# Splitting the second half's inverse-transform residual add across ScalarE, GpSimd and VectorE

A Trainium2 kernel in raw Bass, reviewed for correctness before it was run.

## The reference

~~~python
import numpy as np
import jax
import jax.numpy as jnp
def _softmax(x, axis=-1):
    return jax.nn.softmax(x, axis=axis)
def _gelu(x):
    return jax.nn.gelu(x, approximate=True)
def _silu(x):
    return jax.nn.silu(x)
def _sigmoid(x):
    return jax.nn.sigmoid(x)
def _layernorm(x, axis=-1, eps=1e-05):
    m = jnp.mean(x, axis=axis, keepdims=True)
    v = jnp.var(x, axis=axis, keepdims=True)
    return (x - m) / jnp.sqrt(v + eps)
def _scatter_add(tgt, idx, src, axis=0):
    return tgt.at[idx].add(src)
def _segment_sum(src, seg, n):
    return jax.ops.segment_sum(src, seg, n)
kernel_name = 'mk_perceiver_d1_seqx_r2_d69334'
def setup_inputs(seed: int=0):
    np.random.seed(seed)
    _w = jnp.asarray
    def _rec_inputs():
        import jax
        import jax.numpy as jnp
        _rk = jax.random.key(seed)
        x = -0.0002928 + 1 * jax.random.normal(jax.random.fold_in(_rk, 1), (32, 32, 512), jnp.float32)
        _lenS = 32 - jax.random.randint(jax.random.fold_in(_rk, 7), (32,), 0, max(1, 32 // 4) + 1, jnp.int32)
        _lenS2 = 257 - jax.random.randint(jax.random.fold_in(_rk, 8), (32,), 0, max(1, 257 // 4) + 1, jnp.int32)
        _ctx_1024P = jax.random.normal(jax.random.fold_in(_rk, 11), (32, 16, 512), jnp.float32)
        _ctx_1024c = jax.random.dirichlet(jax.random.fold_in(_rk, 511), 0.3 * jnp.ones((16,), jnp.float32), (32, 257))
        _ctx_1024t = jnp.einsum('bsk,bkd->bsd', _ctx_1024c, _ctx_1024P)
        _ctx_1024t = _ctx_1024t * jax.lax.rsqrt(jnp.mean(jnp.square(_ctx_1024t)) + 1e-12) * 0.953939
        ctx_1024 = -1.39393e-06 + 0.999914 * (_ctx_1024t + 0.3 * jax.random.normal(jax.random.fold_in(_rk, 611), (32, 257, 512), jnp.float32))
        _validS = jnp.arange(32)[None, :] < _lenS[:, None]
        _validS2 = jnp.arange(257)[None, :] < _lenS2[:, None]
        _causal = jnp.tril(jnp.ones((32, 32), dtype=bool))
        mask_1x1xSxS2_ik0 = jnp.where(jnp.broadcast_to(_validS2[0:1, None, None, :], (1, 1, 32, 257)), 0, 1).astype(jnp.int32)
        return (x, ctx_1024, mask_1x1xSxS2_ik0)
    x, ctx_1024, mask_1x1xSxS2_ik0 = _rec_inputs()
    def _L0_xattn_setup():
        import jax, jax.numpy as jnp
        import numpy as np
        B, S, D, H = (2, 1024, 512, 16)
        DK = D // H
        key = jax.random.key(seed)
        ks = jax.random.split(key, 12)
        std = 1.0 / np.sqrt(D)
        inp = {'query': jax.random.normal(ks[0], (B, S, D), jnp.float32), 'key': jax.random.normal(ks[1], (B, S, D), jnp.float32), 'value': jax.random.normal(ks[2], (B, S, D), jnp.float32), 'mask': jnp.tril(jnp.ones((S, S), jnp.int32))[None, None, :, :], 'Wq': jax.random.normal(ks[3], (D, D), jnp.float32) * std, 'bq': jax.random.normal(ks[4], (D,), jnp.float32) * std, 'Wk': jax.random.normal(ks[5], (D, D), jnp.float32) * std, 'bk': jax.random.normal(ks[6], (D,), jnp.float32) * std, 'Wv': jax.random.normal(ks[7], (D, D), jnp.float32) * std, 'bv': jax.random.normal(ks[8], (D,), jnp.float32) * std, 'Wo': jax.random.normal(ks[9], (D, D), jnp.float32) * std, 'bo': jax.random.normal(ks[10], (D,), jnp.float32) * std}
        return inp
    _L0_xattn_all = _L0_xattn_setup()
    _L0_xattn_in = {k: v for k, v in _L0_xattn_all.items() if k in ('Wq', 'bq', 'Wk', 'bk', 'Wv', 'bv', 'Wo', 'bo')}
    del _L0_xattn_all
    def _L0_attn_setup():
        import jax, jax.numpy as jnp
        import numpy as np
        D = 512
        def _bind(a, b):
            return jnp.fft.irfft(jnp.fft.rfft(a, axis=-1) * jnp.fft.rfft(b, axis=-1), n=a.shape[-1], axis=-1)
        def _unbind(s, q):
            return jnp.fft.irfft(jnp.fft.rfft(s, axis=-1) * jnp.conj(jnp.fft.rfft(q, axis=-1)), n=q.shape[-1], axis=-1)
        key = jax.random.key(seed)
        ks = jax.random.split(key, 7)
        scale = 1.0 / np.sqrt(D)
        x = jax.random.normal(ks[0], (4, 2048, D), dtype=jnp.float32)
        Wq = jax.random.normal(ks[1], (D, D), dtype=jnp.float32) * scale
        Wk = jax.random.normal(ks[2], (D, D), dtype=jnp.float32) * scale
        Wv = jax.random.normal(ks[3], (D, D), dtype=jnp.float32) * scale
        bq = jnp.zeros((D,), jnp.float32)
        bk = jnp.zeros((D,), jnp.float32)
        bv = jnp.zeros((D,), jnp.float32)
        return {'x': x, 'Wq': Wq, 'bq': bq, 'Wk': Wk, 'bk': bk, 'Wv': Wv, 'bv': bv}
    _L0_attn_all = _L0_attn_setup()
    _L0_attn_in = {k: v for k, v in _L0_attn_all.items() if k in ('Wq', 'bq', 'Wk', 'bk', 'Wv', 'bv')}
    del _L0_attn_all
    def _L0_ffn_setup():
        import jax, jax.numpy as jnp
        import numpy as np
        D = 512
        H = 2048
        E = 8
        B, N = (2, 1024)
        key = jax.random.key(seed)
        ks = jax.random.split(key, 5)
        x = jax.random.normal(ks[0], (B, N, D), dtype=jnp.float32)
        W1 = jax.random.normal(ks[1], (E, D, H), dtype=jnp.float32) / np.sqrt(D)
        W2 = jax.random.normal(ks[2], (E, H, D), dtype=jnp.float32) / np.sqrt(H)
        Wg = jax.random.normal(ks[3], (D, E), dtype=jnp.float32) / np.sqrt(D)
        bg = jax.random.normal(ks[4], (E,), dtype=jnp.float32) * 0.01
        return {'x': x, 'W1': W1, 'W2': W2, 'Wg': Wg, 'bg': bg}
    _L0_ffn_all = _L0_ffn_setup()
    _L0_ffn_in = {k: v for k, v in _L0_ffn_all.items() if k in ('W1', 'W2', 'Wg', 'bg')}
    del _L0_ffn_all
    return {'x': x, 'ctx_1024': ctx_1024, 'mask_1x1xSxS2_ik0': mask_1x1xSxS2_ik0, 'L0_xattn_Wq': _L0_xattn_in['Wq'], 'L0_xattn_bq': _L0_xattn_in['bq'], 'L0_xattn_Wk': _L0_xattn_in['Wk'], 'L0_xattn_bk': _L0_xattn_in['bk'], 'L0_xattn_Wv': _L0_xattn_in['Wv'], 'L0_xattn_bv': _L0_xattn_in['bv'], 'L0_xattn_Wo': _L0_xattn_in['Wo'], 'L0_xattn_bo': _L0_xattn_in['bo'], 'L0_attn_Wq': _L0_attn_in['Wq'], 'L0_attn_bq': _L0_attn_in['bq'], 'L0_attn_Wk': _L0_attn_in['Wk'], 'L0_attn_bk': _L0_attn_in['bk'], 'L0_attn_Wv': _L0_attn_in['Wv'], 'L0_attn_bv': _L0_attn_in['bv'], 'L0_ffn_W1': _L0_ffn_in['W1'], 'L0_ffn_W2': _L0_ffn_in['W2'], 'L0_ffn_Wg': _L0_ffn_in['Wg'], 'L0_ffn_bg': _L0_ffn_in['bg']}
def reference(x, ctx_1024, mask_1x1xSxS2_ik0, L0_xattn_Wq, L0_xattn_bq, L0_xattn_Wk, L0_xattn_bk, L0_xattn_Wv, L0_xattn_bv, L0_xattn_Wo, L0_xattn_bo, L0_attn_Wq, L0_attn_bq, L0_attn_Wk, L0_attn_bk, L0_attn_Wv, L0_attn_bv, L0_ffn_W1, L0_ffn_W2, L0_ffn_Wg, L0_ffn_bg):
    import jax
    import jax.numpy as jnp
    def _L0_xattn_ref(query, key, value, mask, Wq, bq, Wk, bk, Wv, bv, Wo, bo):
        import jax, jax.numpy as jnp
        import numpy as np
        B, S, D, H = (2, 1024, 512, 16)
        DK = D // H
        b = query.shape[0]
        Q = query @ Wq.T + bq
        K = key @ Wk.T + bk
        V = value @ Wv.T + bv
        Q = Q.reshape(b, -1, H, DK).transpose(0, 2, 1, 3)
        K = K.reshape(b, -1, H, DK).transpose(0, 2, 1, 3)
        V = V.reshape(b, -1, H, DK).transpose(0, 2, 1, 3)
        scores = jnp.einsum('bhqd,bhkd->bhqk', Q, K) / jnp.sqrt(jnp.float32(DK))
        scores = jnp.where(mask == 0, -jnp.inf, scores)
        weights = jax.nn.softmax(scores, axis=-1)
        attn = jnp.einsum('bhqk,bhkd->bhqd', weights, V)
        attn = attn.transpose(0, 2, 1, 3).reshape(b, -1, D)
        return attn @ Wo.T + bo
    def _L0_attn_ref(x, Wq, bq, Wk, bk, Wv, bv):
        import jax, jax.numpy as jnp
        import numpy as np
        D = 512
        def _bind(a, b):
            return jnp.fft.irfft(jnp.fft.rfft(a, axis=-1) * jnp.fft.rfft(b, axis=-1), n=a.shape[-1], axis=-1)
        def _unbind(s, q):
            return jnp.fft.irfft(jnp.fft.rfft(s, axis=-1) * jnp.conj(jnp.fft.rfft(q, axis=-1)), n=q.shape[-1], axis=-1)
        q = jnp.einsum('bsd,de->bse', x, Wq) + bq
        k = jnp.einsum('bsd,de->bse', x, Wk) + bk
        v = jnp.einsum('bsd,de->bse', x, Wv) + bv
        x_k = _bind(k, v)
        s = jnp.sum(x_k, axis=1, keepdims=True)
        out = _unbind(s, q)
        return out
    def _L0_ffn_ref(x, W1, W2, Wg, bg):
        import jax, jax.numpy as jnp
        import numpy as np
        D = 512
        H = 2048
        E = 8
        B, N = (2, 1024)
        b, n, d = x.shape
        e = Wg.shape[1]
        xf = x.reshape(b * n, d)
        logits = xf @ Wg + bg
        one_hot = jax.nn.one_hot(jnp.argmax(logits, axis=-1), e, dtype=x.dtype)
        h = jax.nn.gelu(jnp.einsum('td,edh->eth', xf, W1), approximate=True)
        y = jnp.einsum('eth,ehd->etd', h, W2)
        out = jnp.einsum('etd,te->td', y, one_hot)
        return out.reshape(b, n, d)
    x = x + _L0_xattn_ref(_layernorm(x, axis=-1), ctx_1024, ctx_1024, mask_1x1xSxS2_ik0, L0_xattn_Wq, L0_xattn_bq, L0_xattn_Wk, L0_xattn_bk, L0_xattn_Wv, L0_xattn_bv, L0_xattn_Wo, L0_xattn_bo)
    x = x + _L0_attn_ref(_layernorm(x, axis=-1), L0_attn_Wq, L0_attn_bq, L0_attn_Wk, L0_attn_bk, L0_attn_Wv, L0_attn_bv)
    x = x + _L0_ffn_ref(_layernorm(x, axis=-1), L0_ffn_W1, L0_ffn_W2, L0_ffn_Wg, L0_ffn_bg)
    return x
_drawn_inputs = setup_inputs
def setup_inputs(seed=0):
    import zlib
    import numpy as np
    out = dict(_drawn_inputs(seed))
    spreads = {'L0_attn_bq': (0.0, 0.1), 'L0_attn_bk': (0.0, 0.1), 'L0_attn_bv': (0.0, 0.1)}
    factors = {'L0_xattn_bk': 64.0,
     'L0_ffn_W1': 57.772,
     'L0_ffn_W2': 48.014,
     'L0_ffn_Wg': 51.044,
     'L0_ffn_bg': 64.0}
    for name, (base, spread) in spreads.items():
        noise = np.random.default_rng([zlib.crc32(name.encode()), seed]).standard_normal(out[name].shape)
        drawn = base * np.exp(spread * noise) if base else spread * noise
        out[name] = jnp.asarray(drawn.astype(out[name].dtype))
    for name, factor in factors.items():
        out[name] = (out[name] * factor).astype(out[name].dtype)
    return out
~~~

## The kernel before

This version passed the check below.

Parts that the change does not touch are left out, as marked.

~~~python
from contextlib import ExitStack
from itertools import count
import concourse.bass as bass
from concourse import mybir
F32 = mybir.dt.float32
F16 = mybir.dt.float16
I32 = mybir.dt.int32
U32 = mybir.dt.uint32
ALU = mybir.AluOpType
ACT = mybir.ActivationFunctionType
AX_X = mybir.AxisListType.X
P = 128
B, S, D = 32, 32, 512
L = 257
H = 16
DK = D // H
KC = D // P
HC = P // DK
T = B * S
NT = T // P
PB = 2
STEPS = B // PB
BIAS_TILES = {3: (0, 1), 6: (2, 3), 9: (4, 5), 10: (6, 7)}
SUM_STEPS = {1: 0, 4: 1, 7: 2}
HALF_SUM_STEPS = {2: 0, 5: 1, 8: 2}
LAST_ROWS = 4 * PB * (D // P)
LM = 256
PAIRS = PB * KC
P_BLOCKS = 2 * KC * LM // P + 1
E, FF = 8, 2048
FC = FF // P
CAP = 160
CB = CAP - P
ROUNDS = -(-T // CAP)
PIECES = 8
NF = D // 2
HT = NT // 2
EPS = 1e-5
SX = 2.0 ** 8
SW = 2.0 ** 12
SK = 2.0 ** 6
SP_ = 2.0 ** 12
SF = 2.0 ** 8
SG = 2.0 ** 6
S2 = 2.0 ** 7
SH = 2.0 ** 3
NEG = -1e30
ISD = 1.0 / (float(DK) ** 0.5)
def perceiver_block(nc, i, out):
    ctx = ExitStack()
    with ctx:
        def sem(name):
            return ctx.enter_context(nc.semaphore(name))
        KB = 1024
        arena = ctx.enter_context(nc.sbuf_tensor("arena", [P, 204 * KB // 4], F32))
        banks = [ctx.enter_context(nc.psum_tensor(f"bank{n}", [P, 512], F32)) for n in range(8)]
        BA, BB, BC, BD, BE, BF, BG, BH = banks
        PROJ_BANKS = (BA, BB, BE)
        SCORE_BANKS = (BC, BD, BF, BH)
        HALF = P // 2
        TR_BANKS = (BF, BG, BH, BE)
        FIRST_PROJ = (BA, BB, BE, BC, BD, BA, BB, BC)
        Q_BANKS = (BA, BD, BB, BA, BB, BA, BB, BG)
        FOLD_BANKS = (BC, BA, BD, BB)
        H_BANKS = (BA, BB, BE, BF)
        FIRST_BANKS = (BG, BH, BA, BB)
# ... lines 67 to 177 left out
        W_HALF = 4 * KB
# ... lines 179 to 185 left out
        wt = [[[view(base + n * W_HALF // 2, [2, D], F16) for n in range(2)] for base in (a_at[k] + W_HALF, a_at[k])]
              for k in range(3)]
        xhat0 = view(wt_off, [NT, D], F32)
        q_f = [view(wt_off + 4 * W_HALF + n * 2 * KB, [D], F32) for n in range(2)]
        wk_stage, wv_stage = ctx_stage[1], wt_stage[2]
        wq = [view(a_at[2] + n * W_HALF, [KC, D], F16) for n in range(2)]
        wq_stage = view(p_off, [KC, D], F32)
        wo_stage = wt_sum
        xhat1 = view(q_off, [NT, D], F32)
        ln1T = [[view(wk_off + (half * 2 + n) * 4 * KB, [KC, D], F16) for n in range(2)] for half in range(2)]
        fa = Region(stage_off, 204 * KB)
        dft_off = fa.at
        dft = [fa.take([2, 2, NF], F16) for _ in range(2)]
        idft = fa.take([KC, NF], F32)
        wf_off = fa.at
        wf = [[fa.take([KC, D], F16) for _ in range(2)] for _ in range(3)]
        assert fa.at <= kT_off
        spec_off = fa.at
        spec = [[fa.take([KC, D], F32) for _ in range(2)] for _ in range(3)]
        after_spec = fa.at
        prod = view(dft_off, [2, D], F32)
        PW = KC * 512
        PIECE = 8 * KB
        e_stage = ([view((172 + 8 * n) * KB, [PW], F32) for n in range(4)]
                   + [view(q_off + n * PIECE, [PW], F32) for n in range(4)])
        assert q_off + 4 * PIECE <= wo_off
        def is_first(n):
            return isinstance(n, int) and n == 0
        def piece_stage(n, k):
            return k % 4 if is_first(n) else k
        def piece_landed(n, k):
            if is_first(n):
                return 16 * (k // 4) + 16
            return n * 16 + 32 if k < 4 else n * 16
        assert wo_off + 3 * PIECE <= dft_off and after_spec + PIECE <= 172 * KB
        piece_at = [wo_off, wo_off + PIECE, wo_off + 2 * PIECE, after_spec,
                    wf_off, wf_off + PIECE, wf_off + 2 * PIECE, dft_off]
        w_hl = [[view(at + n * PIECE // 2, [PW], F16) for n in range(2)] for at in piece_at]
        l2_f = xhat1
        l2_hl = [[view(wk_off + (half * 2 + n) * 4 * KB, [HT, D], F16) for n in range(2)] for half in range(2)]
        def l2_tile(n, t):
            return l2_hl[t // HT][n][:, t % HT]
        ea = Region(spec_off, after_spec)
        l2T = ea.take([NT, 2, KC, P], F16)
        hid_hl = [ea.take([FC, CAP], F16) for _ in range(2)]
        hid_f = [ea.take([2, CAP], F32) for _ in range(4)]
        xs = ea.take([2, KC, CAP], F16)
        x_rows = [ea.take([2 * D], F16), ea.take([2 * D], F16, parts=CB)]
        y_rows = [ea.take([D], F32), ea.take([P], F32)]
        x2_rows = [ea.take([D], F32), ea.take([P], F32)]
        names = """x_landed0 x_landed1 x_landed2 ident_landed consts_landed wq_landed first_landed0 first_landed1 first_landed2 first_landed3 wv_landed wo_landed0 wo_landed1 ctxl_landed bias_landed
        ctx_landed0 ctx_landed1 dft_landed idft_landed wt_landed0 wt_landed1 wt_landed2 ab_landed out_landed
        vlast_stored vl_landed last_zero last_f32 last_f16 p_last_ready pt_landed0 pt_landed1
        fill_ready first_hi first_lo bv_hi bv_lo k_bias_done ln_var ln_rstd ln_out tr_ps tr_hi tr_free w_hi w_lo bq_done q_ps q_f32 q_hi q_lo ctxl_split last_ps last_hi last_lo
        x_biased proj_ps proj_hi proj_free split_hi split_lo s_ps s_free s_max s_neg exp_done
        sums_sc recip_done p_hi p_lo q_ready vl_ready pe_waits pv_ps pv_hi pv_free att_copied
        wo_ps x1_done fold_ps fold_hi fold_free wt_sums wt_halves wt_rows ab_split abias_ps abias_done wt_hi wt_lo spec_ps spec_done
        products unbound irfft_ps x2_done chain_dve chain_pool pool_waits
        gate_landed l2_shift l2_normal x2_stored l2_stored x_rows_landed own_done xt_ps ids_ps wg_split l2_hi l2_lo lt_ps lt_done logits_ps onehot_done rank_ps count_ps routed
        e_landed0 e_landed1 e_landed2 e_landed3 e_landed4 e_landed5 e_landed6 e_landed7 e_hi e_lo perm_done first_ps xs_done h_ps gelu_done h_hi h_lo
        y_ps y_main y_head y_out ids_done rows_landed scattered ranks_moved""".split()
        s = {n: sem(n) for n in names}
        def proj_bank(n):
            return PROJ_BANKS[n % 3]
        pv_rows = BG[:].rearrange("p (c b h q) -> p c b h q", b=PB, c=KC, h=2)
        def mixing_of(st):
            k, n = divmod(st - 3, 3)
            return (k, n) if 0 <= k < 3 and n < 2 else None
        def from_zero(count):
            return max(count, 0) if isinstance(count, int) else count
        def lnT_tile(n, t):
            return lnT[n][:, :, t * P:(t + 1) * P]
        def ln1T_tile(n, t):
            return ln1T[t // HT][n][:, :, t % HT * P:(t % HT + 1) * P]
        def hl_passes(a, b):
            return ((a[0], b[0]), (a[0], b[1]), (a[1], b[0]))
        block = ctx.enter_context(nc.Block())
        @block.sync
        def _(sp):
# ... lines 265 to 267 left out
            sp.dma_start(wv_stage, i["wv_t"]).then_inc(s["wv_landed"], 16)
            sp.dma_start(x_tok[:, 0:2], i["x_t"][:, 0:2]).then_inc(s["x_landed0"], 16)
            sp.dma_start(x_tok[:, 2:HT], i["x_t"][:, 2:HT]).then_inc(s["x_landed1"], 16)
            sp.dma_start(ident, i["ident"]).then_inc(s["ident_landed"], 16)
            for src, dst in ((i["ident16"], ident16), (i["bq"], bq_col), (i["bk"], bk_col),
# ... lines 273 to 277 left out
            sp.dma_start(wq_stage, i["wq_t"]).then_inc(s["wq_landed"], 16)
            sp.dma_start(x_tok[:, HT:NT], i["x_t"][:, HT:NT]).then_inc(s["x_landed2"], 16)
            sp.dma_start(ctxl_stage, i["ctx_last"]).then_inc(s["ctxl_landed"], 16)
            sp.dma_start(ab_stage, i["ab"]).then_inc(s["ab_landed"], 16)
# ... lines 282 to 346 left out
            for half in range(2):
                sp.wait_ge(s["l2_lo"], half * HT + HT)
                for n in range(2):
                    sp.dma_start(l2_rows[half, n], l2_hl[half][n]).then_inc(s["l2_stored"], 16)
            sp.wait_ge(s["e_lo"], PIECES - 4)
            load_piece(0, 0, PIECES - 1)
            sp.wait_ge(s["x2_done"], NT)
            sp.dma_start(i["x2_dram"].rearrange("(t p) d -> p t d", p=P), x_tok).then_inc(s["x2_stored"], 16)
            for k in range(PIECES):
                if k < 4:
# ... lines 357 to 373 left out
        def _(pool):
            g = nc.gpsimd
            def power(n):
                ts = slice(LN_GROUPS[n][0], LN_GROUPS[n][-1] + 1)
                pool.wait_ge(s["ln_var"], n + 1)
                g.tensor_tensor(rstd[:, ts], var_eps[:, ts], minus_half[:, ts], ALU.pow).then_inc(s["ln_rstd"], 1)
            g.memset(minus_half, -0.5).then_inc(s["chain_pool"], 1)
            g.memset(vl_cur, 0.0).then_inc(s["last_zero"], 1)
            pool.wait_ge(s["chain_pool"], 1)
            def query_hi(n):
                pool.wait_ge(s["q_f32"], n + 1)
# ... lines 385 to 395 left out
            def last_keys(m, b):
                js = slice(b * KC, b * KC + KC)
                pool.wait_ge(s["recip_done"], m * 2 + (1 + b))
                pool.sem_inc(s["pool_waits"], 1)
                g.tensor_tensor(p_last_f[:, js], sm[:, js, LM], recip[:, js], ALU.mult).then_inc(s["last_f32"], 1)
                pool.wait_ge(s["last_f32"], m * 2 + (1 + b))
                pool.sem_inc(s["pool_waits"], 1)
                both = p_last_f[:, js].unsqueeze(1).broadcast_to((P, 2, KC))
                g.tensor_copy(p_last[b][:, :, 0, js], both).then_inc(s["last_f16"], 1)
                pool.wait_ge(s["last_f16"], m * 2 + (1 + b))
                pool.sem_inc(s["pool_waits"], 1)
                g.tensor_tensor(p_last[b][:, :, 1, js], both, p_last[b][:, :, 0, js], ALU.subtract
                                ).then_inc(s["p_last_ready"], 1)
            def queries_of(st):
                if not is_first(st):
                    pool.wait_ge(s["s_ps"], st * PAIRS)
                    pool.sem_inc(s["pool_waits"], 1)
                for n in range(2):
                    if is_first(st) and n == 1:
# ... lines 415 to 423 left out
            def last_values(m):
                if is_first(m):
                    pool.wait_ge(s["vl_landed"], 64)
                else:
                    pool.wait_ge(s["pv_ps"], m * 2)
                pool.sem_inc(s["pool_waits"], 1)
                g.tensor_tensor(vl_cur[0:LAST_ROWS],
                                vl_all[:, bass.ds(m, 1), :].broadcast_to((LAST_ROWS, PAIRS, P)),
                                diag.unsqueeze(2).broadcast_to((LAST_ROWS, PAIRS, P)), ALU.mult
                                ).then_inc(s["vl_ready"], 1)
            def attention_rows(m, last=False):
                if last:
                    pool.wait_ge(s["p_last_ready"], 2 * STEPS)
                else:
                    pool.wait_ge(s["vl_ready"], m + 2)
                pool.sem_inc(s["pool_waits"], 1)
                pool.wait_ge(s["pv_free"], m * 2 + 2)
                pool.sem_inc(s["pool_waits"], 1)
                for n in range(2):
                    for r in range(HC):
# ... lines 444 to 447 left out
                pool.wait_ge(s["att_copied"], m * (2 * HC) + 2 * HC)
                pool.sem_inc(s["pool_waits"], 1)
            def step(st, nxt=True):
                last_values(st)
# ... lines 452 to 466 left out
            query_hi(KC + 1)
            last_block_constants()
            pool.wait_ge(s["bv_lo"], 1)
            last_values(0)
            query_hi(KC + 2)
            last_keys(0, 0)
            last_keys(0, 1)
            query_hi(KC + 3)
            queries_of(1)
            step(1)
            with pool.Fori(1, STEPS // 2 - 1) as k:
                for par in range(2):
                    step(k * 2 + par)
            step(STEPS - 2)
            step(STEPS - 1, nxt=False)
            attention_rows(STEPS - 1, last=True)
            def l2_lo(t):
                pool.wait_ge(s["l2_hi"], t + 1)
                g.tensor_tensor(l2_tile(1, t), l2_f[:, t, :], l2_tile(0, t), ALU.subtract).then_inc(s["l2_lo"], 1)
            for n in range(2, 5):
                power(n)
            pool.wait_ge(s["unbound"], 4)
            for t in LN_GROUPS[4]:
                l2_lo(t)
            power(5)
            l2_lo(LN_GROUPS[5][0])
            l2_lo(LN_GROUPS[5][1])
            power(6)
            out_rows = (out.rearrange("b q d -> (b q) d"), out.rearrange("b q (j d) -> (b q j) d", d=P))
            x2_dram_rows = (i["x2_dram"], i["x2_dram"].rearrange("t (j d) -> (t j) d", d=P))
            row_ids, row_counts = (ids[0], quarter_ids), (T, T * KC)
            def scatter(n, e):
                for part in range(2):
                    pool.wait_ge(s["y_out" if part else "y_head"], n + 1)
                    pool.sem_inc(s["pool_waits"], 1)
                    g.indirect_dma_start(out=out_rows[part], out_offset=bass.IndirectOffsetOnAxis(
                                             ap=row_ids[part][:, e, 1:2].bitcast(U32), axis=0),
                                         in_=y_rows[part], in_offset=None, bounds_check=row_counts[part] - 1,
                                         oob_is_err=False
                                         ).then_inc(s["scattered"], 16)
            def gather_tokens(e):
                for part in range(2):
                    g.indirect_dma_start(out=x_rows[part], out_offset=None, in_=i["l2_dram"],
                                         in_offset=bass.IndirectOffsetOnAxis(ap=ids[part][:, e, 0:1].bitcast(U32), axis=0)
                                         ).then_inc(s["x_rows_landed"], 16)
            def expert(n, e):
                if e + 1 < E:
                    pool.wait_ge(s["xt_ps"], n)
                    pool.sem_inc(s["pool_waits"], 1)
                    gather_tokens(e + 1)
                if e > 0:
# ... lines 518 to 524 left out
            def round_(r, first=False):
                pool.wait_ge(s["ids_done"], r + 1)
                pool.sem_inc(s["pool_waits"], 1)
                if not first:
                    gather_tokens(0)
# ... lines 530 to 535 left out
            with pool.If(pool.value_load(more_rounds[0:1, 0:1], min_val=0, max_val=1) > 0):
                with pool.Fori(1, ROUNDS) as r:
                    pool.wait_ge(s["scattered"], r * (32 * E))
                    pool.sem_inc(s["pool_waits"], 1)
                    round_(r)
                pool.wait_ge(s["scattered"], 32 * E * ROUNDS)
            pool.wait_ge(s["scattered"], 32 * E)
        @block.scalar
        def _(act):
# ... lines 545 to 578 left out
            def first_step():
                for k in range(KC):
                    act.wait_ge(s[f"first_landed{k}"], 32)
                    hi(wk[0][:, k], wk_stage[:, k], SW).then_inc(s["first_hi"], 1)
                    hi(ctx_hl[0][0][:, k], ctx_stage[0][:, k], SX).then_inc(s["first_hi" if k < KC - 1 else "split_hi"], 1)
                weight_hi(wv, wv_stage, "wv_landed")
                for c in range(KC):
# ... lines 586 to 612 left out
                for rows in (B, 2 * B):
                    hi(vl_cur[rows:rows + 1].rearrange("p (b c) x -> p b c x", b=PB),
                       bv_stage[rows:rows + 1].unsqueeze(1).broadcast_to((1, PB, KC, P)), SX).then_inc(s["bv_hi"], 1)
                query(4)
                query(5)
# ... lines 618 to 629 left out
            def mixing_weights_rows(k):
                act.wait_ge(s["wt_halves"], 2 * k + 2)
                a.activation(wt_sum[0:1, 1], wt_b[k][0:1, 0], ACT.Copy)
                a.activation(wt_sum[0:1, 0], wt_b[k][0:1, 1], ACT.Copy).then_inc(s["wt_rows"], 1)
            def fold_hi(n):
                act.wait_ge(s["fold_ps"], n + 1)
# ... lines 636 to 694 left out
            def piece_hi(n, k):
                at = piece_stage(n, k)
                act.wait_ge(s[f"e_landed{at}"], piece_landed(n, k))
                hi(w_hl[k][0], e_stage[at], SG if k < 4 else S2).then_inc(s["e_hi"], 1)
            tokens_hi(ln1T_tile, NT, 0)
            act.wait_ge(s["abias_done"], 1)
            def l2_split(t):
                if t in LN_GROUPS[5]:
                    act.wait_ge(s["l2_normal"], t - HT + 1)
                else:
                    act.wait_ge(s["ln_out"], 2 * NT + (t + 1 if t < HT else t - 1))
                hi(l2_tile(0, t), l2_f[:, t, :], 1.0).then_inc(s["l2_hi"], 1)
            def gate_transpose_out(t):
                act.wait_ge(s["lt_ps"], t + 1)
                a.activation(l2T[:, t].rearrange("p h c x -> p (h c x)"), (BG, BH)[t % 2][:].bitcast(F16), ACT.Copy
                             ).then_inc(s["lt_done"], 1)
            for n, (m, c, half) in enumerate(SPEC_ORDER):
                if n == 6:
                    tokens_hi(ln1T_tile, NT, 1)
                act.wait_ge(s["spec_ps"], n + 1)
                a.activation(spec[m][half][:, c, :], (BC, BD)[n % 2][:], ACT.Identity,
                             bias=dft_bias[:, c, m:m + 1], scale=1.0 / (SX * SF)).then_inc(s["spec_done"], 1)
                if n in EARLY_PIECES:
                    piece_hi(0, EARLY_PIECES.index(n))
                if n == 18:
                    act.wait_ge(s["gate_landed"], 16 * 9)
                    hi(wg_hl[0], wg_stage, SG).then_inc(s["wg_split"], 1)
                if n == 20:
                    for t in range(HT):
                        l2_split(t)
            act.wait_ge(s["unbound"], 2)
            for t in range(HT):
                gate_transpose_out(t)
            act.wait_ge(s["l2_shift"], 1)
            for t in LN_GROUPS[5]:
                a.activation(l2_f[:, t, :], x_tok[:, t, :], ACT.Identity, bias=shift[:, t:t + 1],
                             scale=rstd[:, t:t + 1]).then_inc(s["l2_normal"], 1)
                l2_split(t)
            act.wait_ge(s["unbound"], 4)
            gate_transpose_out(HT)
            l2_split(HT + 2)
            gate_transpose_out(HT + 1)
            l2_split(HT + 3)
            gate_transpose_out(HT + 2)
            gate_transpose_out(HT + 3)
            for k in range(4, PIECES - 2):
                piece_hi(0, k)
            def expert(n, prev=True, nxt=True):
                for k in range(FC // 2):
                    act.wait_ge(s["h_ps"], n * 8 + k + 1)
                    act.wait_ge(s["h_lo"], from_zero(n * 8 + k - 3))
                    a.activation(hid_f[k % 4], H_BANKS[k % 4][:, 0:2 * CAP].rearrange("p (c x) -> p c x", c=2),
                                 ACT.Gelu_apprx_tanh, scale=1.0 / (SX * SG)).then_inc(s["gelu_done"], 1)
# ... lines 748 to 776 left out
        def _(dve):
# ... lines 778 to 781 left out
            def variances(ts, scale=1.0):
                for t in ts:
                    last = v.bn_aggr(mean_var[:, t, :], stats[:, t, :])
                last.then_inc(s["chain_dve"], 1)
                dve.wait_ge(s["chain_dve"], next(chain))
                v.tensor_scalar(var_eps[:, ts[0]:ts[-1] + 1], mean_var[:, ts[0]:ts[-1] + 1, 1], EPS, scale, ALU.add,
                                ALU.mult).then_inc(s["ln_var"], 1)
# ... lines 789 to 801 left out
            def token_stats(half):
# ... lines 803 to 805 left out
                last.then_inc(s["chain_dve"], 1)
                dve.wait_ge(s["chain_dve"], next(chain))
                variances(LN_GROUPS[half])
            def k_first(c):
# ... lines 810 to 820 left out
            def scores(st, j):
                bank = SCORE_BANKS[j % 4]
                dve.wait_ge(s["s_ps"], st * PAIRS + j + 1)
                v.scalar_tensor_tensor(sm[:, j, :], bank[:, 0:L], bank[:, L:L + 1], mask_bias,
                                       ALU.add, ALU.add).then_inc(s["s_free"], 1)
            def maxima(st, b):
                js = slice(b * KC, b * KC + KC)
# ... lines 828 to 845 left out
            def first_step():
                v.memset(fill, 1.0).then_inc(s["fill_ready"], 1)
                for k in range(KC):
# ... lines 849 to 854 left out
                    lo(ctx_hl[0][1][:, k], ctx_stage[0][:, k], SX, ctx_hl[0][0][:, k]
                       ).then_inc(s["first_lo" if k < KC - 1 else "split_lo"], 1)
                weight_lo(0, wv, wv_stage)
                for c in range(KC):
# ... lines 859 to 1007 left out
            def x1(t):
                dve.wait_ge(s["wo_ps"], t + 1)
                v.scalar_tensor_tensor(x_tok[:, t, :], (BE, BF, BA, BB)[t % 4][:], 1.0 / (SX * SW), x_tok[:, t, :],
                                       ALU.mult, ALU.add).then_inc(s["x1_done"], 1)
                dve.wait_ge(s["x1_done"], t + 1)
                return v.bn_stats(stats[:, t, :], x_tok[:, t, :])
# ... lines 1014 to 1016 left out
            last.then_inc(s["chain_dve"], 1)
            dve.wait_ge(s["chain_dve"], next(chain))
            variances(LN_GROUPS[2])
            x1(HT)
# ... lines 1021 to 1025 left out
            last.then_inc(s["chain_dve"], 1)
            dve.wait_ge(s["chain_dve"], next(chain))
            variances(LN_GROUPS[3])
            normalise(3, xhat1)
            def piece_lo(n, k):
                dve.wait_ge(s["e_hi"], n * 8 + k + 1)
                lo(w_hl[k][1], e_stage[piece_stage(n, k)], SG if k < 4 else S2, w_hl[k][0]).then_inc(s["e_lo"], 1)
            rr, ii, ri, ir = (bind_sums[:, n] for n in range(4))
            a1, a2, b2 = (lhs_bind[:, n] for n in range(3))
            def bind(half, parity):
# ... lines 1036 to 1039 left out
                dve.wait_ge(s["spec_done"], BIND_SPECTRA[half][parity])
                v.tensor_tensor(prod, k_, v_, ALU.mult).then_inc(s["products"], 1)
                dve.wait_ge(s["products"], done + 1)
                v.reduce_sum(bind_sums[:, 0:2, parity, bs], by_batch, AX_X).then_inc(s["products"], 1)
                dve.wait_ge(s["products"], done + 2)
                v.tensor_tensor(prod[:, 0], k_[:, 0], v_[:, 1], ALU.mult)
                v.tensor_tensor(prod[:, 1], k_[:, 1], v_[:, 0], ALU.mult).then_inc(s["products"], 1)
                dve.wait_ge(s["products"], done + 3)
                v.reduce_sum(bind_sums[:, 2:4, parity, bs], by_batch, AX_X).then_inc(s["products"], 1)
                dve.wait_ge(s["products"], done + 4)
                at = (slice(None), parity, bs)
                v.tensor_tensor(a1[at], rr[at], ii[at], ALU.subtract)
                v.tensor_tensor(a2[at], ri[at], ir[at], ALU.add)
                last = v.tensor_tensor(b2[at], ii[at], rr[at], ALU.subtract)
                if parity == 0:
                    last.then_inc(s["chain_dve"], 1)
                    dve.wait_ge(s["chain_dve"], next(chain))
                    at = (slice(0, 1), 0, bs)
                    v.tensor_copy(a1[at], rr[at])
                    v.tensor_copy(b2[at], ii[at])
                    last = v.memset(a2[at], 0.0)
                last.then_inc(s["chain_dve"], 1)
                dve.wait_ge(s["chain_dve"], next(chain))
            def unbind(half, parity):
                bs = slice(half * (B // 2), (half + 1) * (B // 2))
                def over_tokens(z):
                    return z[:, parity, bs].unsqueeze(2).broadcast_to((P, B // 2, S))
                def part(m, r):
                    return spec[m][half][:, 2 * parity + r].rearrange("p (b q) -> p b q", q=S)
                n = half * 2 + parity
                dve.wait_ge(s["spec_done"], UNBIND_SPECTRA[half][parity])
                for r, (c0, c1) in enumerate(((a1, a2), (a2, b2))):
                    v.tensor_tensor(part(1, r), part(0, 0), over_tokens(c0), ALU.mult)
                    v.tensor_tensor(prod[:, r].rearrange("p (b q) -> p b q", q=S), part(0, 1), over_tokens(c1), ALU.mult
                                    ).then_inc(s["products"], 1)
                for r in range(2):
                    dve.wait_ge(s["products"], UNBIND_PRODUCTS[half][parity] + 1 + r)
                    last = v.tensor_tensor(part(1, r), part(1, r), prod[:, r].rearrange("p (b q) -> p b q", q=S), ALU.add)
                last.then_inc(s["unbound"], 1)
                dve.wait_ge(s["unbound"], n + 1)
            def x2(t):
                bank = (BA, BB, BE, BF)[t % 4]
                even, odd = bank[:, 0:NF], bank[:, NF:D]
                both = x_tok[:, t, :].rearrange("p (h n) -> p h n", h=2)
                dve.wait_ge(s["irfft_ps"], t + 1)
                v.tensor_tensor(both, both, even.unsqueeze(1).broadcast_to((P, 2, NF)), ALU.add
                                ).then_inc(s["chain_dve"], 1)
                dve.wait_ge(s["chain_dve"], next(chain))
                v.tensor_tensor(both[:, 0], both[:, 0], odd, ALU.add)
                v.tensor_tensor(both[:, 1], both[:, 1], odd, ALU.subtract).then_inc(s["x2_done"], 1)
                dve.wait_ge(s["x2_done"], t + 1)
                return v.bn_stats(stats[:, t, :], x_tok[:, t, :])
            def l2_lo(t):
                dve.wait_ge(s["l2_hi"], t + 1)
                v.tensor_tensor(l2_tile(1, t), l2_f[:, t, :], l2_tile(0, t), ALU.subtract).then_inc(s["l2_lo"], 1)
            piece_lo(0, 0)
            bind(0, 0)
            tokens_lo(ln1T_tile, NT, range(HT, NT))
            unbind(0, 0)
            piece_lo(0, 1)
            bind(0, 1)
            unbind(0, 1)
            piece_lo(0, 2)
            bind(1, 0)
            for t in range(HT):
                last = x2(t)
            last.then_inc(s["chain_dve"], 1)
            dve.wait_ge(s["chain_dve"], next(chain))
            variances(LN_GROUPS[4], SX ** -2)
            dve.wait_ge(s["wg_split"], 1)
# ... lines 1110 to 1114 left out
            for n, (t, u) in ((5, LN_GROUPS[5]), (6, LN_GROUPS[6])):
                x2(t)
                x2(u).then_inc(s["chain_dve"], 1)
                dve.wait_ge(s["chain_dve"], next(chain))
                variances((t, u), SX ** -2)
                if n == 5:
# ... lines 1121 to 1123 left out
            normalise(6, l2_f)
            dve.wait_ge(s["l2_lo"], HT + 2)
            for t in LN_GROUPS[6]:
                l2_lo(t)
# ... lines 1128 to 1133 left out
            v.scalar_tensor_tensor(
                logits, BC[:, 0:NT * E].rearrange("p (t e) -> p t e", e=E), 1.0 / (SX * SG), by_tile(bg_bc),
                ALU.mult, ALU.add).then_inc(s["chain_dve"], 1)
            dve.wait_ge(s["chain_dve"], next(chain))
            v.reduce_max(top, logits, AX_X).then_inc(s["chain_dve"], 1)
            dve.wait_ge(s["chain_dve"], next(chain))
            v.tensor_tensor(is_max, logits, by_expert(top), ALU.is_equal).then_inc(s["chain_dve"], 1)
            dve.wait_ge(s["chain_dve"], next(chain))
            v.tensor_tensor(score, is_max, by_tile(rank_order), ALU.mult).then_inc(s["chain_dve"], 1)
            dve.wait_ge(s["chain_dve"], next(chain))
            v.reduce_max(top2, score, AX_X).then_inc(s["chain_dve"], 1)
            dve.wait_ge(s["chain_dve"], next(chain))
            v.tensor_tensor(onehot16, score, by_expert(top2), ALU.is_equal).then_inc(s["onehot_done"], 1)
            dve.wait_ge(s["onehot_done"], 1)
            v.tensor_tensor(own_ids, onehot16.unsqueeze(3).broadcast_to((P, NT, E, 2)),
                            tok_ids.unsqueeze(2).broadcast_to((P, NT, E, 2)), ALU.mult).then_inc(s["own_done"], 1)
            dve.wait_ge(s["rank_ps"], 1)
            v.scalar_tensor_tensor(slot_of, BD[:, 0:NT * E].rearrange("p (t e) -> p t e", e=E), 1.0, onehot16,
                                   ALU.add, ALU.mult).then_inc(s["chain_dve"], 1)
            dve.wait_ge(s["chain_dve"], next(chain))
            v.reduce_max(own_rank, slot_of, AX_X).then_inc(s["chain_dve"], 1)
            dve.wait_ge(s["chain_dve"], next(chain))
            def slots(rank):
                for half in range(2):
# ... lines 1158 to 1211 left out
            def round_(r, first):
                if first:
                    slots(slot_of[:, :, 0])
                    dve.wait_ge(s["count_ps"], 1)
                    v.reduce_max(most, BE[:, 0:E], AX_X).then_inc(s["chain_dve"], 1)
                    dve.wait_ge(s["chain_dve"], next(chain))
                    v.tensor_scalar(more_rounds, most, float(CAP), None, ALU.is_gt).then_inc(s["routed"], 1)
# ... lines 1219 to 1243 left out
        def _(pe):
# ... lines 1245 to 1459 left out
            def spectra(ns):
                for n in ns:
                    mm, c, half = SPEC_ORDER[n]
                    pe.wait_ge(s["spec_done"], from_zero(n - 1))
                    split_product((BC, BD)[n % 2][:], wf[mm], ln1T[half],
                                  lambda k: (slice(None), k, slice(c * P, (c + 1) * P)),
                                  lambda k: (slice(None), k, slice(None))).then_inc(s["spec_ps"], 1)
            def back(t, parity):
                pe.wait_ge(s["x2_done"], from_zero(t - 3))
                pe.wait_ge(s["unbound"], 2 * (t // HT) + parity + 1)
                return product((BA, BB, BE, BF)[t % 4][:, parity * NF:(parity + 1) * NF],
                               [(spec[1][t // HT][:, c, t % HT * P:(t % HT + 1) * P], idft[:, c, :])
                                for c in (2 * parity, 2 * parity + 1)])
            def gate_transpose(t):
                pe.wait_ge(s["l2_lo"], t + 1)
                pe.wait_ge(s["lt_done"], from_zero(t - 1))
                bank = (BG, BH)[t % 2][:].bitcast(F16)
                for n in range(2):
                    for c in range(KC):
                        slot = n * KC + c
                        last = m.transpose(bank[:, slot * P:(slot + 1) * P], l2_tile(n, t)[:, c * P:(c + 1) * P], ident16)
                last.then_inc(s["lt_ps"], 1)
            def gate(t):
                pe.wait_ge(s["lt_done"], t + 1)
                return product(BC[:, t * E:(t + 1) * E],
                               [(l2T[:, t, u, c, :], wg_hl[z][:, c, :]) for c in range(KC)
                                for u, z in ((0, 0), (0, 1), (1, 0))])
            spectra(range(6))
            transpose_tokens(NT, xhat1, 1)
            spectra(range(6, 12))
            pe.wait_ge(s["tr_free"], 2 * NT)
            spectra(range(12, 16))
            pe.wait_ge(s["idft_landed"], 16)
            for t in range(HT):
                for parity in range(2):
                    last = back(t, parity)
                last.then_inc(s["irfft_ps"], 1)
            spectra(range(16, 24))
            for t in range(HT, NT):
                back(t, 0)
            for t in range(HT, NT):
                back(t, 1).then_inc(s["irfft_ps"], 1)
            for t in range(HT):
                gate_transpose(t)
            pe.wait_ge(s["wg_split"], 2)
            pe.wait_ge(s["spec_done"], 24)
            for t in range(HT):
                gate(t)
            gate_transpose(HT)
            gate_transpose(HT + 1)
            gate_transpose(HT + 2)
            gate(HT)
            gate_transpose(HT + 3)
            for t in range(HT + 1, NT):
                last = gate(t)
            last.then_inc(s["logits_ps"], 1)
            def keep_clock(times):
                for _ in range(times):
                    m.matmul(BF[:].rearrange("p (c x) -> p c x", c=KC), ones16,
                             ones16.unsqueeze(1).broadcast_to((P, KC, P)), start=True, stop=True)
            keep_clock(WAIT_FILLERS[0])
# ... lines 1521 to 1525 left out
            last.then_inc(s["rank_ps"], 1)
            product(BE[:, 0:E], [(ones16, onehot16[:, k, :]) for k in range(NT)]).then_inc(s["count_ps"], 1)
            def first_gather():
                keep_clock(WAIT_FILLERS[1])
# ... lines 1530 to 1619 left out
SPEC_ORDER = ([(m, 2 * a + r, 0) for a in range(2) for m in (1, 2, 0) for r in range(2)]
              + [(m, 2 * a + r, 1) for ms in ((1, 2), (0,)) for a in range(2) for m in ms for r in range(2)])
BIND_SPECTRA = ((4, 10), (16, 20))
UNBIND_SPECTRA = ((6, 12), (22, 24))
BIND_PRODUCTS = ((0, 6), (12, 16))
UNBIND_PRODUCTS = ((4, 10), (20, 22))
EARLY_PIECES = (1, 7, 13, 19)
WAIT_FILLERS = (4, 5)
OUT_STEPS = (10, 12)
FILLERS = 11
LN_GROUPS = [range(HT), range(HT, NT)] * 2 + [range(HT), range(HT, HT + 2), range(HT + 2, NT)]
def host_constants():
# ... lines 1632 to 1656 left out
    return {
# ... lines 1658 to 1663 left out
        "own_head": np.tile(np.repeat(np.eye(2, dtype=np.float32), DK, 0), (2, 1)),
        "slot_iota": np.tile(np.arange(1, CAP + 1, dtype=np.float32), (P, 1)),
        "tri16": np.triu(np.ones((P, P), np.float16), 1),
        "ones16": np.ones((P, P), np.float16),
        "rank_order": np.tile(np.arange(E, 0, -1, dtype=np.float32), (P, 1)),
        "tok_ids": np.stack([np.arange(T), np.arange(T) - 2 * T], 1).reshape(NT, P, 2).swapaxes(0, 1).astype(np.float16),
        "id_offset": np.tile(np.array([0, 2 * T], np.float32), (P, 1)),
        "quarter_offset": np.stack([np.arange(P) // CB, np.arange(P) // CB + 2 * T * KC], 1).astype(np.float32),
        "diag": np.tile(np.eye(PAIRS, dtype=np.float32), (LAST_ROWS // PAIRS, 1)),
# ... lines 1673 to 1703 left out
def kernel(**inputs):
# ... lines 1705 to 1709 left out
    i = {n: nc.dram_tensor(f"in_{n}", a.shape, mybir.dt.from_np(a.dtype), kind="ExternalInput").ap()
         for n, a in arrays.items()}
    i["vlast_dram"] = nc.dram_tensor("vlast_dram", (2, B, D), F16, kind="Internal").ap()
    i["l2_dram"] = nc.dram_tensor("l2_dram", (T, 2 * D), F16, kind="Internal").ap()
    i["x2_dram"] = nc.dram_tensor("x2_dram", (T, D), F32, kind="Internal").ap()
    out = nc.dram_tensor("out", (B, S, D), F32, kind="ExternalOutput").ap()
# ... lines 1716 to 1719 left out
~~~

## The change

For the last four token tiles, the even part of the inverse real transform is ready on the PE before the odd part. The change has the scalar engine copy that part out of PSUM into `even_f`, a view over the value-spectrum buffer `spec[2][0]`. GpSimd then adds it into both halves of each `x_tok` row, so the vector engine only adds and subtracts the odd part. Three semaphores, `even_ps`, `even_out` and `even_added`, carry the chain, and GpSimd's `l2_lo` work is reordered around it to shorten the tail before routing.

~~~diff
--- before.py
+++ after.py
@@ -203,8 +203,9 @@
         spec_off = fa.at
         spec = [[fa.take([KC, D], F32) for _ in range(2)] for _ in range(3)]
         after_spec = fa.at
         prod = view(dft_off, [2, D], F32)
+        even_f = spec[2][0].rearrange("p k (h n) -> p k h n", h=2)[:, :, 0, :]
         PW = KC * 512
         PIECE = 8 * KB
         e_stage = ([view((172 + 8 * n) * KB, [PW], F32) for n in range(4)]
                    + [view(q_off + n * PIECE, [PW], F32) for n in range(4)])
@@ -239,9 +240,9 @@
         fill_ready first_hi first_lo bv_hi bv_lo k_bias_done ln_var ln_rstd ln_out tr_ps tr_hi tr_free w_hi w_lo bq_done q_ps q_f32 q_hi q_lo ctxl_split last_ps last_hi last_lo
         x_biased proj_ps proj_hi proj_free split_hi split_lo s_ps s_free s_max s_neg exp_done
         sums_sc recip_done p_hi p_lo q_ready vl_ready pe_waits pv_ps pv_hi pv_free att_copied
         wo_ps x1_done fold_ps fold_hi fold_free wt_sums wt_halves wt_rows ab_split abias_ps abias_done wt_hi wt_lo spec_ps spec_done
-        products unbound irfft_ps x2_done chain_dve chain_pool pool_waits
+        products unbound even_ps even_out even_added irfft_ps x2_done chain_dve chain_pool pool_waits
         gate_landed l2_shift l2_normal x2_stored l2_stored x_rows_landed own_done xt_ps ids_ps wg_split l2_hi l2_lo lt_ps lt_done logits_ps onehot_done rank_ps count_ps routed
         e_landed0 e_landed1 e_landed2 e_landed3 e_landed4 e_landed5 e_landed6 e_landed7 e_hi e_lo perm_done first_ps xs_done h_ps gelu_done h_hi h_lo
         y_ps y_main y_head y_out ids_done rows_landed scattered ranks_moved""".split()
         s = {n: sem(n) for n in names}
@@ -484,12 +485,18 @@
                 pool.wait_ge(s["l2_hi"], t + 1)
                 g.tensor_tensor(l2_tile(1, t), l2_f[:, t, :], l2_tile(0, t), ALU.subtract).then_inc(s["l2_lo"], 1)
             for n in range(2, 5):
                 power(n)
-            pool.wait_ge(s["unbound"], 4)
-            for t in LN_GROUPS[4]:
-                l2_lo(t)
+            for t in range(HT, NT):
+                pool.wait_ge(s["even_out"], t - HT + 1)
+                both = x_tok[:, t, :].rearrange("p (h n) -> p h n", h=2)
+                g.tensor_tensor(both, both, even_f[:, t - HT].unsqueeze(1).broadcast_to((P, 2, NF)), ALU.add
+                                ).then_inc(s["even_added"], 1)
+            l2_lo(0)
+            l2_lo(1)
             power(5)
+            l2_lo(2)
+            l2_lo(3)
             l2_lo(LN_GROUPS[5][0])
             l2_lo(LN_GROUPS[5][1])
             power(6)
             out_rows = (out.rearrange("b q d -> (b q) d"), out.rearrange("b q (j d) -> (b q j) d", d=P))
@@ -722,8 +729,11 @@
                 if n == 20:
                     for t in range(HT):
                         l2_split(t)
             act.wait_ge(s["unbound"], 2)
+            for t in range(HT, NT):
+                act.wait_ge(s["even_ps"], t - HT + 1)
+                a.activation(even_f[:, t - HT], (BA, BB, BE, BF)[t % 4][:, 0:NF], ACT.Copy).then_inc(s["even_out"], 1)
             for t in range(HT):
                 gate_transpose_out(t)
             act.wait_ge(s["l2_shift"], 1)
             for t in LN_GROUPS[5]:
@@ -1081,11 +1091,14 @@
                 bank = (BA, BB, BE, BF)[t % 4]
                 even, odd = bank[:, 0:NF], bank[:, NF:D]
                 both = x_tok[:, t, :].rearrange("p (h n) -> p h n", h=2)
                 dve.wait_ge(s["irfft_ps"], t + 1)
-                v.tensor_tensor(both, both, even.unsqueeze(1).broadcast_to((P, 2, NF)), ALU.add
-                                ).then_inc(s["chain_dve"], 1)
-                dve.wait_ge(s["chain_dve"], next(chain))
+                if t < HT:
+                    v.tensor_tensor(both, both, even.unsqueeze(1).broadcast_to((P, 2, NF)), ALU.add
+                                    ).then_inc(s["chain_dve"], 1)
+                    dve.wait_ge(s["chain_dve"], next(chain))
+                else:
+                    dve.wait_ge(s["even_added"], t - HT + 1)
                 v.tensor_tensor(both[:, 0], both[:, 0], odd, ALU.add)
                 v.tensor_tensor(both[:, 1], both[:, 1], odd, ALU.subtract).then_inc(s["x2_done"], 1)
                 dve.wait_ge(s["x2_done"], t + 1)
                 return v.bn_stats(stats[:, t, :], x_tok[:, t, :])
@@ -1495,9 +1508,9 @@
                     last = back(t, parity)
                 last.then_inc(s["irfft_ps"], 1)
             spectra(range(16, 24))
             for t in range(HT, NT):
-                back(t, 0)
+                back(t, 0).then_inc(s["even_ps"], 1)
             for t in range(HT, NT):
                 back(t, 1).then_inc(s["irfft_ps"], 1)
             for t in range(HT):
                 gate_transpose(t)
~~~

## The check

The check is the build for the chip, then a run in the instruction-level simulator with its race detector on. The run must end, and the outputs must be finite and agree with the reference within bounds. The ways it can end:

A. it passes
B. a data race: two accesses to the same memory (SBUF, PSUM or DRAM) that nothing orders, a PSUM bank conflict among them
C. a semaphore race: a wait that different increments can meet, or an increment or clear that is not ordered with a wait and can change what the wait sees
D. deadlock or hang: instructions wait on each other for ever, whether the build finds the cycle, the simulator stops, or the run times out
E. NaN or inf turns up in an output or on the way
F. wrong values: finite, but they differ from the reference by more than the check allows
G. a read of memory that was never written or still holds another tile's data, or an access out of bounds
H. the build refuses the kernel: no space, an operand or instruction that the hardware rules do not allow, or a check of the builder such as low-precision accumulation
I. the chip stops the program with an error

## The review, before the run

Sizes are NT = 8, HT = 4, NF = 256. Tiles 4 to 7 use banks BA, BB, BE and BF.

**PSUM banks (least trusted).**
- The PE runs `back(t, 0).then_inc(s["even_ps"], 1)` for tiles 4 to 7, filling columns 0:256 of BA, BB, BE and BF. It then runs `back(t, 1)`, filling columns 256:512 of the same banks.
- ScalarE now reads `(BA, BB, BE, BF)[t % 4][:, 0:NF]` after `even_ps`. Before the change nothing read a bank between its two halves, because `x2` waited for `irfft_ps`.
- `back(t, 1)` waits only for `x2_done >= t - 3`, which is 1 to 4 and met by the first half, and for `unbound >= 4`.
- `unbound` 4 comes from `unbind(1, 1)` on VectorE, which needs `spec_done` 24. ScalarE raises that before it starts the copies.
- `even_out` is waited on only by GpSimd, and `even_added` only by `x2`, which runs after `irfft_ps`. No path leads from the ScalarE read of a bank to the PE write of `back(t, 1)` in it.
- The columns are disjoint, but the bank and partitions are the same. The Trainium skill's PSUM page says two engines in one bank and quadrant collide even at disjoint columns, and that synchronisation must be by bank.
- Likely timing keeps them apart. Three other `back` products lie between `back(7, 0)` and `back(7, 1)`, and a 256-column copy is short. That is luck rather than order.
- The missing line is a wait on `even_out >= t - HT + 1` before `back(t, 1)`.

**`even_f` storage.**
- `spec[2][0]` is last read by `bind(0, 1)`, which precedes `unbound` 2. ScalarE waits for that before the copies. Safe.
- `l2T` takes 16 KB from `spec_off`, covering only `spec[0]`. `xs`, `x_rows` and `y_rows` do overlay `even_f`, but they are filled after routing, which depends on `x2` and so on `even_added`. Safe.

**`x_tok` rows 4 to 7.**
- The earlier VectorE accesses precede `unbound` 3, hence `even_ps`, `even_out` and the GpSimd add.
- VectorE waits for `even_added >= t - HT + 1` before its odd add. The DRAM store waits for `x2_done >= NT`. Safe.

**Counts.**
- Each new semaphore has one producer, four increments and waits 1 to 4. No two engines feed the same one.
- For t >= HT both the `chain_dve` increment and its `next(chain)` are dropped, so the chain stays aligned.
- `l2_lo` still rises in tile order on GpSimd, and VectorE still waits for `HT + 2`.

**Deadlock.**
- `back(4..7, 0)` needs `unbound` 3 and first-half `x2_done`; neither needs the new copies.
- `power(5)` needs `x2(4)` and `x2(5)`, which need `irfft_ps` 6 and `even_added` 2. All four GpSimd adds come first, and the PE issues `back(t, 1)` before any `gate_transpose`.
- `gate_transpose(2)` needs `l2_lo(2)`, which follows `power(5)`. Nothing under `power(5)` needs `gate_transpose_out`. No cycle.

**Removed `pool.wait_ge(s["unbound"], 4)`.** `l2_lo` overwrites the old `ln1T[0][1]`. Its `l2_hi` wait already follows `spec_ps` 21, and that half is last read by spectrum 11. Safe.

**Shapes, legality and numerics.**
- `even_f[:, t - HT]` is [P, 256] and broadcasts to [P, 2, 256].
- GpSimd touches SBUF only, and the ScalarE copy is fp32.
- The sum order is unchanged: x, plus even, plus or minus odd.
- The three extra semaphores fit within the 256 on the core, of which some are reserved.

The remaining uncertainty is whether the detector treats disjoint columns of one bank as a conflict. The kernel puts even tiny outputs in separate banks (logits in BC, ranks in BD, counts in BE), which suggests that bank granularity matters.

A 0.29, B 0.61, C 0.02, D 0.02, E 0.01, F 0.02, G 0.01, H 0.01, I 0.01

Forecast: B

## The result

The version failed with a data race.

~~~text
PsumBankConflict: PSUM bank conflict (core 0): PE WRITE(bank0) and the earlier Activation READ(bank0) both use PSUM bank 0, partitions 0-31, and nothing orders them: the earlier instruction is Activation instruction #516 and engine PE is only synchronized with Activation instructions through #515. Two engines may not access one 2048-byte PSUM bank within the same 32-partition quadrant at the same time, reads included and whether or not their bytes overlap (here partitions 0-127 on Activation and 0-127 on PE): the bank is one single-ported RAM per partition and the hardware does not arbitrate. On trn2 the NEFF runs to completion and NRT reports TRAINIUM_NC_ERROR_TYPE_PSUM_COLLISION (NRT_EXEC_COMPLETED_WITH_ERR, code 1004), a colliding read can return corrupted data and a colliding Activation or DVE write is mostly dropped; measured for every pairing of a PE write, an Activation read or write and a DVE read or write in one block, clean across quadrants and across banks. Order the two with a semaphore wait, or put them on different banks. (neuron-cc's scheduler fences such pairs, in a pass concourse does not run; Tile serializes the accesses to each PSUM bank.)
Prior Instruction I-2320 : ACT Activation wait:S[even_ps]>=1 out=[dt.float32@arena_set+37888:[[52224, 128], [1, 256]]] in=[dt.float32@bank0_set:[[512, 128], [1, 256]], 0, 1, 0] func=ActivationFunctionType.Copy  update:S[even_out]++1
Current Instruction I-6756 :  PE Matmult wait:S[unbound]>=4 out=[dt.float32@bank0_set+256:[[512, 128], [1, 256]]] in=[dt.float32@arena_set+23040:[[52224, 128], [1, 256]], dt.float32@arena_set+36864:[[52224, 128], [1, 128]]] start_tensor_calc=True stop_tensor_calc=False tile_size=(128, 128) tile_position=(0, 0) 
~~~

## The repair

A later version passed the same check. Against the failing version:

~~~diff
--- before.py
+++ after.py
@@ -1505,18 +1505,19 @@
             pe.wait_ge(s["idft_landed"], 16)
             for t in range(HT):
                 for parity in range(2):
                     last = back(t, parity)
                 last.then_inc(s["irfft_ps"], 1)
             spectra(range(16, 24))
             for t in range(HT, NT):
                 back(t, 0).then_inc(s["even_ps"], 1)
             for t in range(HT, NT):
+                pe.wait_ge(s["even_out"], t - HT + 1)
                 back(t, 1).then_inc(s["irfft_ps"], 1)
             for t in range(HT):
                 gate_transpose(t)
             pe.wait_ge(s["wg_split"], 2)
             pe.wait_ge(s["spec_done"], 24)
             for t in range(HT):
                 gate(t)
             gate_transpose(HT)
             gate_transpose(HT + 1)
~~~

## Why

The conflict is between a new reader of a PSUM bank and a PE write whose waits were chosen before that reader existed.

**The reader.** After the change the scalar engine runs `act.wait_ge(s["even_ps"], t - HT + 1)`. It then copies `(BA, BB, BE, BF)[t % 4][:, 0:NF]` into `even_f[:, t - HT]` and raises `even_out`. In the message, the earlier instruction waits for `S[even_ps]>=1`, reads `bank0` and updates `even_out`. That is the first trip, t = 4, on BA.

**The writer.** The PE instruction writes `bank0_set+256`, the odd columns, and waits for `S[unbound]>=4`.
- `back(4, 1)` takes c = 2 first, from `spec[1][1]`.
- The copy's destination 37888 is the start of `spec[2][0]`. `spec[1][1]` lies 2048 floats below it, at 35840, and c = 2 adds 1024, giving 36864.
- That is the operand address in the message, so this is the first matmul of `back(4, 1)`. `stop_tensor_calc=False` fits, since the c = 3 product follows.

**What orders them.** `back(4, 1)` waits for `x2_done >= 1`, which comes from the first half. It also waits for `unbound >= 4`, raised by `unbind(1, 1)` after `spec_done` 24.
- The last `spec_done` increment stands in the scalar engine's code before the new copies. So the PE knows that engine only up to the point before the copy. This agrees with "only synchronized with Activation instructions through #515", the copy being #516.
- `even_out` was awaited by GpSimd alone.
- `even_added` reaches `x2` on VectorE, which also waits for `irfft_ps`, an increment made by `back(t, 1)` itself. Neither leads back to the PE in time.

In the old version nothing read a bank between its even and odd products. `x2` read both halves after `irfft_ps`, so splitting the PE work into two loops was safe.

**The repair.** It is one line, `pe.wait_ge(s["even_out"], t - HT + 1)`, placed before each `back(t, 1)`. The copy raises `even_out` when it completes, so the PE cannot write a bank's second half until its first half has been read.
- With t = 4 to 7 the waits are 1 to 4, one per bank, so all four pairs are covered.
- This is a real ordering and not a silenced check.
- It adds no cycle: each copy waits for `even_ps`, raised by the `back(t, 0)` loop that stands before on the PE, and stands after the scalar engine's wait for `unbound` 2, a count below the 3 that `back(t, 0)` has already waited for.

The `even_f` view, the GpSimd add, the altered `x2` and the moved `l2_lo` calls stay as they were, so they were not the cause of this failure.

**Not settled.** The tool stopped at bank 0; the same conflict on BB, BE and BF is read from the code, not run. Whether the two accesses would have overlapped in time, and what the added wait costs, is not shown.

## On a chip

Yes, if the copy and the odd matmul overlap in time: the Trainium skill's PSUM page reports that a TensorE write beside a ScalarE read in one bank and quadrant raises `PSUM_COLLISION` with status 1004, even at disjoint columns, and that the reader mostly gets wrong data. Here that data would enter `even_f` and then `x_tok` for the second half of the tokens. Nothing shown tells whether they would overlap on a chip: the odd matmul comes after other `back` products and waits for `unbind(1, 1)`, but no run timed the copy against these.

## The review in hindsight

The forecast was right and named the exact pair. The deciding step was listing every wait of `back(t, 1)` and asking which follows the new read: "No path leads from the ScalarE read of a bank to the PE write of `back(t, 1)` in it." It also named the missing line that the repair adds.

One flaw is the closing doubt, "whether the detector treats disjoint columns of one bank as a conflict", which left 0.29 on a pass. The review had already cited the rule that disjoint columns of one bank still collide. The list of endings under The check also counts "a PSUM bank conflict" among the data races. The tool's text says "whether or not their bytes overlap".

The timing remark weighs the PE products and the short copy. It leaves out the wait for `unbind(1, 1)`, which the review had named earlier and which may separate the two further. That does not alter the verdict, since the detector asks for order.

## What to carry to other kernels

When a change adds a reader of a PSUM bank between two writes to it, list the waits of the second write and look for one that follows the new read's completion. Disjoint columns do not help, because the conflict is per 2 KiB bank and 32-partition quadrant. A semaphore raised by the reader orders the engines that wait on it, and those that later waits order after them, so check that the next instruction of another engine on that bank is among what is so ordered.
